# A change to a kernel

A Trainium2 kernel in Tile for eight cores. Each change is traced through the code before it is run; then its result is given, and at the end why.

## The inputs

From the reference program:

~~~python
kernel_name = 'mk_prb_d2_jaxref_r8_2739e7'
~~~

The reference program's inputs, by name, type and shape, before any split over the cores:

~~~text
L0_attn_hidden_states: bfloat16 [4, 512, 256]
L0_attn_w_qkv: bfloat16 [768, 256]
L0_attn_b_qkv: bfloat16 [768]
L0_attn_w_out: bfloat16 [256, 256]
L0_attn_b_out: bfloat16 [256]
L0_ffn_gate_weight: bfloat16 [16, 256]
L0_ffn_w_gate: bfloat16 [16, 256, 176]
L0_ffn_w_up: bfloat16 [16, 256, 176]
L0_ffn_w_down: bfloat16 [16, 176, 256]
L0_ffn_ws_gate: bfloat16 [256, 352]
L0_ffn_ws_up: bfloat16 [256, 352]
L0_ffn_ws_down: bfloat16 [352, 256]
L1_attn_w_qkv: bfloat16 [384, 256]
L1_attn_b_qkv: bfloat16 [384]
L1_attn_w_out: bfloat16 [256, 256]
L1_attn_b_out: bfloat16 [256]
L1_ffn_W1: bfloat16 [7, 256, 256]
L1_ffn_Wg: bfloat16 [7, 256, 256]
L1_ffn_W2: bfloat16 [7, 256, 256]
L1_ffn_Ws1: bfloat16 [256, 256]
L1_ffn_Wsg: bfloat16 [256, 256]
L1_ffn_Ws2: bfloat16 [256, 256]
L1_ffn_gate_w: bfloat16 [256, 7]
L1_ffn_gate_b: bfloat16 [7]
L1_ffn_biases: bfloat16 [7]
~~~

## The kernel

This version passes the check below.

~~~python
from contextlib import ExitStack
import concourse.bass as bass
from concourse import mybir
from concourse.libnrt import (
    PhysicalAddress,
    get_dma_mask_from_physical,
    logical_to_physical_core_id,
)
F32 = mybir.dt.float32
BF16 = mybir.dt.bfloat16
U8 = mybir.dt.uint8
I32 = mybir.dt.int32
F16 = mybir.dt.float16
ALU = mybir.AluOpType
ACTF = mybir.ActivationFunctionType
AX = mybir.AxisListType
ET = mybir.EngineType
GROUPS = [list(range(8))]
EPS = 1e-5
OFF = 72.0
DEN_MAX = 1.0e34
def input_shard_spec():
    return {"L0_attn_hidden_states": (("core_a", "core_b"), None, None)}
def _route(arm, rank):
    phys = logical_to_physical_core_id(arm.logical - arm.logical % 8 + rank)
    pa = PhysicalAddress.from_phys(phys)
    return pa, get_dma_mask_from_physical(arm.pa.phys, phys)
def kernel(tc, ins, outs):
    with ExitStack() as es:
        _build(tc, ins, outs, es)
def _build(tc, ins, outs, es):
    nc = tc.nc
    cst = es.enter_context(tc.sbuf_pool(name="cst", bufs=1))
    wk = es.enter_context(tc.sbuf_pool(name="wk", bufs=2))
    ps = es.enter_context(tc.psum_pool(name="ps", bufs=1))
    es.enter_context(tc.manual_schedule(engines={ET.PE, ET.DVE, ET.Activation}))
    def st(shape, dt, name):
        return cst.tile(shape, dt, name=name, tag=name)
    def psum_t(shape, dt=F32):
        return ps.tile(shape, dt, name="pt", tag="t", bufs=1)
    def psum_m(shape, dt=F32):
        return ps.tile(shape, dt, name="pm", tag="m", bufs=1)
    def psum_b(shape, dt=F32):
        return ps.tile(shape, dt, name="pb", tag="accb", bufs=1)
    def psum_s(shape, dt=F32):
        return ps.tile(shape, dt, name="pss", tag="s", bufs=2)
    mm = nc.tensor.matmul
    peer = st([128, 2, 2, 128], F16, "peer")
    gat = st([128, 7, 2, 256], BF16, "gat")
    cc = es.enter_context(tc.collective(replica_groups=GROUPS, shared_outs=[peer[:], gat[:]], sems=3))
    recv0, recv1, rv = cc.sems
    dr = es.enter_context(tc.tile_pool(name="dr", bufs=1, space=bass.MemoryType.DRAM))
    V, S, G, T = nc.vector, nc.scalar, nc.gpsimd, nc.tensor
    half = nc.sync.partition_id() % 2
    x_in = ins["L0_attn_hidden_states"]
    xa = st([128, 4, 256], BF16, "xa")
    for i, off in ((0, half * 256), (1, 256 - half * 256)):
        nc.sync.dma_start(
            out=xa[:, 2 * i : 2 * i + 2, :],
            in_=x_in[0, bass.ds(off, 256), :].rearrange("(t p) h -> p t h", p=128),
        )
    wq0 = st([128, 6, 256], BF16, "wq0")
    S.dma_start(out=wq0[:], in_=ins["L0_attn_w_qkv"].rearrange("(c p) h -> p c h", p=128))
    b0row = st([128, 128], BF16, "b0row")
    V.memset(b0row[:], 0.0)
    S.dma_start(out=b0row[0:6, :], in_=ins["L0_attn_b_qkv"].rearrange("(c p) -> c p", p=128))
    wsg = st([128, 2, 352], BF16, "wsg")
    wsu = st([128, 2, 352], BF16, "wsu")
    wsd = st([128, 3, 256], BF16, "wsd")
    nc.sync.dma_start(out=wsg[:], in_=ins["L0_ffn_ws_gate"].rearrange("(k p) f -> p k f", p=128))
    nc.sync.dma_start(out=wsu[:], in_=ins["L0_ffn_ws_up"].rearrange("(k p) f -> p k f", p=128))
    gw0 = st([16, 256], BF16, "gw0")
    nc.sync.dma_start(out=gw0[:], in_=ins["L0_ffn_gate_weight"][:, :])
    wo0 = st([128, 2, 256], BF16, "wo0")
    nc.sync.dma_start(out=wo0[:], in_=ins["L0_attn_w_out"].rearrange("(c p) h -> p c h", p=128))
    bo0 = st([128, 256], BF16, "bo0")
    nc.sync.dma_start(out=bo0[:], in_=ins["L0_attn_b_out"][:].partition_broadcast(128))
    wg = st([128, 2, 16, 176], BF16, "wg")
    wu = st([128, 2, 16, 176], BF16, "wu")
    wd = st([128, 22, 256], BF16, "wd")
    wd_v = ins["L0_ffn_w_down"].rearrange("e f h -> (e f) h").rearrange("(c p) h -> p c h", p=128)
    eb = (0, 3, 8, 12, 16)
    cb = (0, 4, 11, 16, 22)
    for i in range(4):
        e0, e1 = eb[i : i + 2]
        for dst, name in ((wg, "L0_ffn_w_gate"), (wu, "L0_ffn_w_up")):
            for k in range(2):
                nc.sync.dma_start(
                    out=dst[:, k, e0:e1, :],
                    in_=ins[name][e0:e1, 128 * k : 128 * k + 128, :].rearrange("e p f -> p e f"),
                )
        if i == 0:
            nc.sync.dma_start(
                out=wsd[:, 0:2, :], in_=ins["L0_ffn_ws_down"][0:256, :].rearrange("(c p) h -> p c h", p=128)
            )
            nc.sync.dma_start(out=wsd[0:96, 2, :], in_=ins["L0_ffn_ws_down"][256:352, :])
        c0, c1 = cb[i : i + 2]
        nc.sync.dma_start(out=wd[:, c0:c1, :], in_=wd_v[:, c0:c1, :])
        if i == 1:
            w1q = st([128, 3, 256], BF16, "w1q")
            nc.sync.dma_start(out=w1q[:], in_=ins["L1_attn_w_qkv"].rearrange("(c p) h -> p c h", p=128))
    w1o = st([128, 2, 256], BF16, "w1o")
    nc.sync.dma_start(out=w1o[:], in_=ins["L1_attn_w_out"].rearrange("(c p) h -> p c h", p=128))
    gw1 = st([128, 2, 7], BF16, "gw1")
    nc.sync.dma_start(out=gw1[:], in_=ins["L1_ffn_gate_w"].rearrange("(k p) e -> p k e", p=128))
    brow = st([128, 4, 32], BF16, "brow")
    bo1 = st([128, 256], BF16, "bo1")
    bv1 = st([128, 64], BF16, "bv1")
    gb1 = st([128, 7], BF16, "gb1")
    bs1 = st([128, 7], BF16, "bs1")
    V.memset(brow[:], 0.0)
    b1 = ins["L1_attn_b_qkv"][:]
    for a in range(2):
        nc.sync.dma_start(
            out=brow[4 * a : 4 * a + 4, :, 0:8],
            in_=b1[128 * a : 128 * a + 128].rearrange("(r j d) -> j r d", r=4, j=4),
        )
    nc.sync.dma_start(out=brow[8:10, :, 0:8], in_=b1[256:320].rearrange("(a r d) -> a r d", a=2, r=4))
    nc.sync.dma_start(out=gb1[:], in_=ins["L1_ffn_gate_b"][:].partition_broadcast(128))
    nc.sync.dma_start(out=bs1[:], in_=ins["L1_ffn_biases"][:].partition_broadcast(128))
    nc.sync.dma_start(out=bv1[:], in_=b1[320:384].partition_broadcast(128))
    W1 = st([128, 8, 2, 256], BF16, "W1")
    Wg = st([128, 8, 2, 256], BF16, "Wg")
    W2 = st([128, 8, 2, 256], BF16, "W2")
    for dst, name in ((W1, "L1_ffn_Ws1"), (Wg, "L1_ffn_Wsg"), (W2, "L1_ffn_Ws2")):
        nc.sync.dma_start(out=dst[:, 7, :, :], in_=ins[name].rearrange("(k p) f -> p k f", p=128))
    for dst, name in ((W1, "L1_ffn_W1"), (Wg, "L1_ffn_Wg"), (W2, "L1_ffn_W2")):
        nc.sync.dma_start(out=dst[:, 0:7, :, :], in_=ins[name].rearrange("e (k p) f -> p e k f", p=128))
    nc.sync.dma_start(out=bo1[:], in_=ins["L1_attn_b_out"][:].partition_broadcast(128))
    id32 = st([128, 128], F32, "id32")
    id16 = st([128, 128], F16, "id16")
    idb = st([128, 128], BF16, "idb")
    idm = st([128, 128], BF16, "idm")
    def ident(t, v):
        G.memset(t[:], 0.0)
        G.affine_select(
            out=t[:], in_=t[:], compare_op=ALU.not_equal, fill=v, base=0, pattern=[[-1, 128]], channel_multiplier=1
        )
    ident(id16, 1.0)
    ident(idb, 1.0)
    ident(id32, 1.0)
    nhalf = st([128, 2], F32, "nhalf")
    V.memset(nhalf[:], -0.5)
    ve = [st([128, 2], F32, f"ve{i}") for i in range(2)]
    col8 = st([128, 1], F32, "col8")
    Wz = st([128, 2, 128], F16, "Wz")
    V.memset(Wz[:], 0.0)
    Wz1 = st([128, 2, 128], BF16, "Wz1")
    V.memset(Wz1[:], 0.0)
    ones8 = st([128, 128], BF16, "ones8")
    V.memset(ones8[:], 0.0)
    V.memset(ones8[:].rearrange("p (r e) -> p r e", r=4)[:, :, 0:8], 1.0)
    bd = st([128, 4, 32], BF16, "bd")
    def bn(src, t, stt, i):
        V.bn_stats(stt[:, i, :], src[:, t, :])
    def rstd(i, c=slice(0, 2)):
        V.tensor_scalar(ve[i][:, c], mv[i][:, c, 1], EPS, None, ALU.add)
        G.tensor_tensor(rs[i][:, c], ve[i][:, c], nhalf[:, c], ALU.pow)
    def norm_to(dst, src, mv, rs, t, i):
        V.tensor_scalar(dst[:, t, :], src[:, t, :], mv[:, i, 0:1], rs[:, i : i + 1], ALU.subtract, ALU.mult)
    xn = st([128, 4, 256], F16, "xn")
    xn32 = st([128, 2, 256], F32, "xn32")
    xnT = st([128, 2, 512], F16, "xnT")
    xnT32 = st([128, 2, 256], F32, "xnT32")
    A = st([128, 2, 256], F16, "A")
    woT = st([128, 2, 256], BF16, "woT")
    M0 = st([128, 2, 256], F16, "M0")
    kb = st([128, 2], F32, "kb")
    rb0 = st([128, 256], F32, "rb0")
    b0c = st([128, 6], BF16, "b0c")
    gT0 = st([128, 2, 16], F32, "gT0")
    tmpT = st([128, 2, 256], F16, "tmpT")
    xr = st([128, 2, 256], F32, "xr")
    stt = [st([128, 2, 6], F32, f"stt{i}") for i in range(2)]
    mv = [st([128, 2, 2], F32, f"mv{i}") for i in range(2)]
    rs = [st([128, 2], F32, f"rs{i}") for i in range(2)]
    nmr = st([128, 2], F32, "nmr")
    pa = psum_m([128, 2, 256])
    for h1 in range(2):
        for o in range(2):
            mm(pa[:, h1, :], wq0[:, o, 128 * h1 : 128 * h1 + 128], wq0[:, 2 + o, :], start=o == 0, stop=o == 1)
    pb0 = psum_b([128, 6])
    mm(pb0[:], b0row[:], idb[:, 0:6], start=True, stop=True)
    bn(xa, 0, stt[0], 0)
    bn(xa, 1, stt[0], 1)
    V.bn_aggr(mv[0][:, 0, :], stt[0][:, 0, :])
    V.bn_aggr(mv[0][:, 1, :], stt[0][:, 1, :])
    rstd(0)
    V.tensor_reduce(col8[:], id32[:, 8::32], AX.X, ALU.add)
    bn(xa, 2, stt[1], 0)
    S.copy(A[:], pa[:])
    norm_to(xn, xa, mv[0], rs[0], 0, 0)
    norm_to(xn, xa, mv[0], rs[0], 1, 1)
    V.scalar_tensor_tensor(nmr[:], mv[0][:, :, 0], -1.0, rs[0][:], ALU.mult, ALU.mult)
    V.tensor_copy(b0c[:], pb0[:])
    for t in range(2):
        S.activation(xn32[:, t, :], xa[:, t, :], ACTF.Identity, bias=nmr[:, t : t + 1], scale=rs[0][:, t : t + 1])
    bn(xa, 3, stt[1], 1)
    V.bn_aggr(mv[1][:, 0, :], stt[1][:, 0, :])
    V.bn_aggr(mv[1][:, 1, :], stt[1][:, 1, :])
    rstd(1)
    S.preload_act_table(ACTF.Exp)
    sel = st([128, 2816], F16, "sel")
    for lo, hi in ((0, 768), (768, 1792), (1792, 2816)):
        v = sel[:, lo:hi]
        G.memset(v, 1.0)
        G.affine_select(
            out=v, in_=v, compare_op=ALU.is_ge, fill=0.0, base=lo, pattern=[[1, hi - lo]], channel_multiplier=-176
        )
        G.affine_select(
            out=v, in_=v, compare_op=ALU.is_ge, fill=0.0, base=175 - lo, pattern=[[-1, hi - lo]],
            channel_multiplier=176,
        )
    bdsel = st([128, 4, 32], BF16, "bdsel")
    G.memset(bdsel[:], 0.0)
    for r in range(4):
        G.memset(bdsel[32 * r : 32 * r + 1, r, :], 1.0)
    offc = st([128, 1], F32, "offc")
    ident(idm, 1.0 / 64)
    mpad = [st([128, 4, 128], BF16, f"mpad{i}") for i in range(2)]
    for t in mpad:
        G.memset(t[:], 0.0)
    wqp = st([128, 2, 8, 128], BF16, "wqp")
    G.memset(wqp[:], 0.0)
    wkp = st([128, 2, 2, 128], BF16, "wkp")
    G.memset(wkp[:], 0.0)
    vp = st([128, 4, 8, 9], BF16, "vp")
    G.memset(vp[:], 1.0)
    kM = st([128, 2, 4, 512], F16, "kM")
    G.memset(kM[:], 0.0)
    ksM = st([128, 2, 4, 128], F16, "ksM")
    G.memset(ksM[:], 0.0)
    def x_transposes(hv):
        pt = psum_t([128, 2, 2, 128], F16)
        for t in range(2):
            for k in range(2):
                T.transpose(pt[:, k, t, :], xn[:, 2 * hv + t, 128 * k : 128 * k + 128], id16[:])
        V.tensor_copy(xnT[:, :, 256 * hv : 256 * hv + 256], pt[:].rearrange("p k t c -> p k (t c)"))
    def transpose2(dst, src, psum, cp):
        pt = psum([128, 2, 2, 128], BF16)
        for oc in range(2):
            for k in range(2):
                T.transpose(pt[:, k, oc, :], src[:, oc, 128 * k : 128 * k + 128], idb[:])
        cp(dst[:], pt[:].rearrange("p k o c -> p k (o c)"))
    x_transposes(0)
    pkb = psum_b([128, 2])
    for h2 in range(2):
        for o in range(2):
            mm(pkb[:, h2 : h2 + 1], wq0[:, 2 + o, 128 * h2 : 128 * h2 + 128], b0c[:, o : o + 1], start=o == 0, stop=o == 1)
    V.tensor_scalar(kb[:], pkb[:], 1.0 / 16, None, ALU.mult)
    ptm = psum_m([128, 2, 256])
    for h2 in range(2):
        for h1 in range(2):
            mm(ptm[:, h2, :], A[:, h1, 128 * h2 : 128 * h2 + 128], xnT[:, h1, 0:256], start=h1 == 0, stop=h1 == 1)
    norm_to(xn, xa, mv[1], rs[1], 2, 0)
    norm_to(xn, xa, mv[1], rs[1], 3, 1)
    for h2 in range(2):
        V.tensor_scalar(tmpT[:, h2, :], ptm[:, h2, :], 1.0 / 16, kb[:, h2 : h2 + 1], ALU.mult, ALU.add)
    x_transposes(1)
    def gate_w():
        pt = psum_t([128, 2, 128])
        for qt in range(2):
            mm(pt[:, qt, :], Wz[:, qt, :], id16[:], start=True, stop=True)
        V.tensor_copy(WT0[:], pt[:].rearrange("p q c -> p (q c)"))
    def m0_mm():
        pm_ = psum_t([128, 2, 256])
        for h1 in range(2):
            for o in range(2):
                mm(pm_[:, h1, :], wq0[:, 4 + o, 128 * h1 : 128 * h1 + 128], woT[:, o, :], start=o == 0, stop=o == 1)
        S.copy(M0[:], pm_[:])
    def rb_mm():
        pb = psum_t([128, 256])
        for o in range(2):
            mm(pb[:], b0c[:, 4 + o : 5 + o].to_broadcast([128, 128]), woT[:, o, :], start=o == 0, stop=o == 1)
        V.tensor_tensor(rb0[:], pb[:], bo0[:], ALU.add)
        for t in range(2):
            G.tensor_tensor(xr[:, t, :], xa[:, t, :], rb0[:], ALU.add)
    PT0 = st([128, 4, 256], F16, "PT0")
    ctxT0 = st([128, 2, 256], F16, "ctxT0")
    def pt_trans(qt):
        pt = psum_t([128, 4, 128], F16)
        for kt in range(4):
            T.transpose(pt[:, kt, :], P0[:, qt, 128 * kt : 128 * kt + 128], id16[:])
        S.copy(PT0[:, :, 128 * qt : 128 * qt + 128], pt[:])
    def ctx_mm():
        pt = psum_t([128, 2, 256])
        for h in range(2):
            for kt in range(4):
                mm(pt[:, h, :], xn[:, kt, 128 * h : 128 * h + 128], PT0[:, kt, :], start=kt == 0, stop=kt == 3)
        S.copy(ctxT0[:], pt[:])
    def up_mm(s, wgate, wup, cols, rhs, tok):
        for which, w in ((0, wgate), (1, wup)):
            for ci, (c, n) in enumerate(cols):
                for k in range(2):
                    mm(s[0:n, which, ci, tok], w(k, c, n), rhs(k), start=k == 0, stop=k == 1)
    wgf = wg[:].rearrange("p k e f -> p k (e f)")
    wuf = wu[:].rearrange("p k e f -> p k (e f)")
    acc0 = [None, None]
    st0 = [False, False]
    pairs = {}
    def acc_of(qt):
        if acc0[qt] is None:
            acc0[qt] = ps.tile([128, 256], F32, name=f"acc0{qt}", tag=("acc", "accb")[qt], bufs=1)
        return acc0[qt]
    def att_out():
        for qt in range(2):
            for h in range(2):
                mm(acc_of(qt)[:], ctxT0[:, h, 128 * qt : 128 * qt + 128], M0[:, h, :],
                   start=not st0[qt], stop=False, skip_group_check=True)
                st0[qt] = True
    def up0(i):
        s = psum_s([128, 2, 2, 256])
        if i < 2:
            cols = [(0, 128), (128, 128)] if i == 0 else [(256, 96)]
            wa, wb_ = (lambda k, c, n: wsg[:, k, c : c + n]), (lambda k, c, n: wsu[:, k, c : c + n])
        else:
            c = 256 * (i - 2)
            cols = [(c, 128), (c + 128, 128)]
            wa, wb_ = (lambda k, c, n: wgf[:, k, c : c + n]), (lambda k, c, n: wuf[:, k, c : c + n])
        up_mm(s, wa, wb_, cols, lambda k: xnT[:, k, 0:256], slice(0, 256))
        n, nn = cols[0][1], len(cols)
        if i < 2:
            sl = wk.tile([128, 2, 256], F32, name="sl2", tag="e1th", bufs=2)
            S.activation(sl[0:n, 0:nn, :], s[0:n, 0, 0:nn, :], ACTF.Tanh, scale=0.5)
        else:
            sl = wk.tile([128, 2, 256], F16, name="sl", tag="e0sl", bufs=3)
            S.activation(sl[0:n, 0:nn, :], s[0:n, 0, 0:nn, :], ACTF.Silu)
        pairs[i] = (s, sl, n, nn)
    def t0(i):
        s, sl, n, nn = pairs[i]
        t = wk.tile([128, 2, 256], F16, name="tt", tag="e0tt", bufs=5)
        if i < 2:
            w = wk.tile([128, 2, 256], F32, name="w2", tag="e1w", bufs=2)
            V.scalar_tensor_tensor(
                w[0:n, 0:nn, :], sl[0:n, 0:nn, :], 1.0, s[0:n, 0, 0:nn, :], ALU.add, ALU.mult
            )
            sl = w
        V.tensor_tensor(t[0:n, 0:nn, :], s[0:n, 1, 0:nn, :], sl[0:n, 0:nn, :], ALU.mult)
        pairs[i] = t
    def wb0(i):
        wb = psum_m([128, 2, 256])
        for ci in range(2):
            c = 256 * (i - 2) + 128 * ci
            mm(wb[:, ci, :], sel[:, c : c + 128], WT0[:], start=True, stop=True)
        a = wk.tile([128, 2, 256], F16, name="aa", tag="e0aa", bufs=11)
        V.tensor_tensor(a[:], wb[:], pairs[i][:], ALU.mult)
        pairs[i] = a
    def down0(i, qt, last=False):
        if i == 0:
            ch = [(wsd[:, 0, :], 128), (wsd[:, 1, :], 128)]
        elif i == 1:
            ch = [(wsd[0:96, 2, :], 96)]
        else:
            ch = [(wd[:, 2 * i - 4, :], 128), (wd[:, 2 * i - 3, :], 128)]
        for ci, (w, n) in enumerate(ch):
            mm(acc_of(qt)[:], pairs[i][0:n, ci, 128 * qt : 128 * qt + 128], w,
               start=not st0[qt], stop=last and ci == len(ch) - 1, skip_group_check=True)
            st0[qt] = True
    wv1 = st([128, 2, 64], BF16, "wv1")
    bq1 = st([128, 8], F32, "bq1")
    bk1 = st([128, 2], F32, "bk1")
    w1oT = st([128, 2, 256], BF16, "w1oT")
    ones1 = st([128, 1], BF16, "ones1")
    V.memset(ones1[:], 1.0)
    gw1f = st([128, 2, 7], F32, "gw1f")
    def prep_q():
        pt = psum_t([128, 2, 3, 128], BF16)
        for k in range(2):
            for oc in range(3):
                T.transpose(pt[:, k, oc, :], w1q[:, oc, 128 * k : 128 * k + 128], idb[:])
        for k in range(2):
            for a in range(2):
                S.copy(
                    wqp[:, k, 4 * a : 4 * a + 4, :].rearrange("p j (r e) -> p j r e", r=4)[:, :, :, 0:8],
                    pt[:, k, a, :].rearrange("p (r j d) -> p j r d", r=4, j=4),
                )
            S.copy(
                wkp[:, k, :, :].rearrange("p a (r e) -> p a r e", r=4)[:, :, :, 0:8],
                pt[:, k, 2, 0:64].rearrange("p (a r d) -> p a r d", a=2, r=4),
            )
        S.copy(wv1[:], pt[:, :, 2, 64:128])
    def prep_b():
        pt = psum_t([128, 10])
        mm(pt[:], brow[:].rearrange("p r e -> p (r e)"), idb[:, 0:10], start=True, stop=True)
        V.tensor_copy(bq1[:], pt[:, 0:8])
        V.scalar_tensor_tensor(bk1[:], col8[:].to_broadcast([128, 2]), 64.0, pt[:, 8:10], ALU.mult, ALU.add)
        V.tensor_copy(gw1f[:], gw1[:])
        V.tensor_scalar(offc[:], col8[:], -OFF * 8.0 ** 0.5 / 64, None, ALU.mult)
        G.tensor_scalar(W2[:, 7, :, :], W2[:, 7, :, :], 0.5, None, ALU.mult)
    def prep_bd():
        pt = psum_t([128, 128])
        mm(pt[:], ones8[:], bdsel[:].rearrange("p r e -> p (r e)"), start=True, stop=True)
        V.tensor_copy(bd[:].rearrange("p r e -> p (r e)"), pt[:])
    up0(0)
    up0(1)
    t0(0)
    pg = psum_t([128, 2, 16], BF16)
    for k in range(2):
        T.transpose(pg[:, k, :], gw0[:, 128 * k : 128 * k + 128], idb[0:16, 0:16])
    V.tensor_copy(gT0[:], pg[:])
    p32 = psum_m([128, 2, 2, 128], F32)
    for t in range(2):
        for k in range(2):
            T.transpose(p32[:, k, t, :], xn32[:, t, 128 * k : 128 * k + 128], id32[:])
    S.copy(xnT32[:], p32[:].rearrange("p k t c -> p k (t c)"))
    P0 = st([128, 2, 512], F16, "P0")
    nm0 = st([128, 2], F32, "nm0")
    sm0 = st([128, 2], F32, "sm0")
    psc = [psum_b([128, 512]), psum_t([128, 512])]
    for qt in range(2):
        for k in range(2):
            mm(psc[qt][:], tmpT[:, k, 128 * qt : 128 * qt + 128], xnT[:, k, :], start=k == 0, stop=k == 1)
    t0(1)
    for qt in range(2):
        V.tensor_reduce(nm0[:, qt : qt + 1], psc[qt][:], AX.X, ALU.max, negate=True)
        S.activation(P0[:, qt, :], psc[qt][:], ACTF.Exp, bias=nm0[:, qt : qt + 1], accum_out=sm0[:, qt : qt + 1])
    plg = psum_m([128, 2, 16])
    for qt in range(2):
        for k in range(2):
            mm(plg[:, qt, :], xnT32[:, k, 128 * qt : 128 * qt + 128], gT0[:, k, :], start=k == 0, stop=k == 1)
    lg0 = st([128, 2, 16], F32, "lg0")
    mx0 = st([128, 2, 8], F32, "mx0")
    ng0 = st([128, 2], F32, "ng0")
    sg0 = st([128, 2], F32, "sg0")
    ex0 = st([128, 2, 16], F32, "ex0")
    Wt0 = st([128, 2, 16], F32, "Wt0")
    WT0 = st([128, 256], F16, "WT0")
    V.tensor_copy(lg0[:], plg[:])
    for qt in range(2):
        V.max(mx0[:, qt, :], lg0[:, qt, :])
    V.tensor_scalar(ng0[:], mx0[:, :, 0], -1.0, None, ALU.mult)
    for qt in range(2):
        S.activation(ex0[:, qt, :], lg0[:, qt, :], ACTF.Exp, bias=ng0[:, qt : qt + 1], accum_out=sg0[:, qt : qt + 1])
    S.preload_act_table(ACTF.Silu)
    V.reciprocal(sm0[:], sm0[:])
    for qt in range(2):
        V.tensor_scalar(P0[:, qt, :], P0[:, qt, :], sm0[:, qt : qt + 1], None, ALU.mult)
    V.reciprocal(sg0[:], sg0[:])
    for qt in range(2):
        V.scalar_tensor_tensor(Wt0[:, qt, :], lg0[:, qt, :], mx0[:, qt, 3:4], ex0[:, qt, :], ALU.is_ge, ALU.mult)
        V.tensor_scalar(Wz[:, qt, 0:16], Wt0[:, qt, :], sg0[:, qt : qt + 1], None, ALU.mult)
    NP = 13
    HOLD = 6
    def prep_sd():
        G.tensor_scalar(wsd[:, 0:2, :], wsd[:, 0:2, :], 0.5, None, ALU.mult)
        G.tensor_scalar(wsd[0:96, 2, :], wsd[0:96, 2, :], 0.5, None, ALU.mult)
    prep_sd()
    extra = {
        2: [lambda: transpose2(woT, wo0, psum_b, S.copy)],
        3: [gate_w],
        4: [lambda: pt_trans(0)],
        5: [lambda: pt_trans(1)],
        6: [m0_mm],
        7: [ctx_mm],
        8: [rb_mm, att_out],
        9: [prep_q],
        10: [prep_b],
        11: [prep_bd, lambda: transpose2(w1oT, w1o, psum_t, S.copy)],
    }
    for i in range(2, NP):
        up0(i)
        for f in extra.get(i, []):
            f()
        if i - 1 >= 3:
            wb0(i - 1)
        if i == 4:
            wb0(2)
        t0(i)
        if i == 3:
            down0(0, 0)
            down0(0, 1)
            down0(1, 0)
            down0(1, 1)
        if i == 5:
            down0(2, 0)
            down0(2, 1)
        if i - 2 >= 3:
            down0(i - 2, 0)
            if i - 2 < HOLD:
                down0(i - 2, 1)
    wb0(NP - 1)
    down0(NP - 2, 0)
    for i in range(HOLD, HOLD + 2):
        down0(i, 1)
    down0(NP - 1, 0, last=True)
    x1 = st([128, 2, 256], F32, "x1")
    y32 = st([128, 2, 256], F32, "y32")
    yT32 = st([128, 2, 2, 128], F32, "yT32")
    yT = st([128, 2, 2, 128], F16, "yT")
    qT = st([128, 2, 4, 256], F16, "qT")
    kT = st([128, 2, 512], F16, "kT")
    SC = 8.0 ** -0.5
    post = {}
    turn = [0]
    def nb(shape, dt=F32):
        turn[0] = (turn[0] + 1) % 3
        return (psum_m, psum_b, psum_t)[turn[0]](shape, dt)
    def x1_stats(t):
        V.tensor_tensor(x1[:, t, :], acc0[t][:], xr[:, t, :], ALU.add)
        bn(x1, t, stt[0], t)
        V.bn_aggr(mv[0][:, t, :], stt[0][:, t, :])
        rstd(0, slice(t, t + 1))
    def y_norm(t):
        V.tensor_scalar(y32[:, t, :], x1[:, t, :], mv[0][:, t, 0:1], rs[0][:, t : t + 1], ALU.subtract, ALU.mult)
        G.tensor_tensor(x1[:, t, :], x1[:, t, :], bo1[:], ALU.add)
    def y_trans(t, cp):
        pt = psum_m([128, 2, 128], F32)
        for k in range(2):
            T.transpose(pt[:, k, :], y32[:, t, 128 * k : 128 * k + 128], id32[:])
        cp(yT[:, t, :, :], pt[:])
        S.copy(yT32[:, t, :, :], pt[:])
    def send(t, dst, sem):
        for arm in tc.SwitchCoreId([ET.Pool], n=128):
            pa_, mask = _route(arm, (arm.logical % 8) ^ 1)
            cc.remote_dma(dst, yT[:, t, :, :], remote_sem=sem, pid=pa_.pnc, routing_id=pa_.rid, dma_engine_mask=mask)
    def q_proj(t, a, psum, eng):
        pq = psum([128, 4, 128])
        for j in range(4):
            for k in range(2):
                mm(pq[:, j, :], wqp[:, k, 4 * a + j, :], yT[:, t, k, :], start=k == 0, stop=k == 1)
        dst = qT[:, a, :, 128 * t : 128 * t + 128]
        if eng is V:
            V.tensor_tensor(dst, pq[:], bq1[:, 4 * a : 4 * a + 4].unsqueeze(2).to_broadcast([128, 4, 128]), ALU.add)
        else:
            for j in range(4):
                S.activation(dst[:, j, :], pq[:, j, :], ACTF.Identity, bias=bq1[:, 4 * a + j : 4 * a + j + 1])
    sq = st([128, 2, 512], BF16, "sq")
    nw = st([128, 2, 128], F32, "nw")
    mk = st([128, 2, 128], U8, "mk")
    ks = st([128, 2, 128], F16, "ks")
    bdm = bd[:].rearrange("p r e -> p (r e)")
    def blk(b):
        return slice(128 * b, 128 * b + 128)
    def k_mm(src, t, b, psum, eng):
        p = psum([128, 2, 128])
        for a in range(2):
            for k in range(2):
                mm(p[:, a, :], wkp[:, k, a, :], src[:, t, k, :], start=k == 0, stop=k == 1)
        for a in range(2):
            S.activation(sq[:, a, blk(b)], p[:, a, :], ACTF.Square, bias=bk1[:, a : a + 1])
        if eng is V:
            V.tensor_tensor(kT[:, :, blk(b)], p[:], bk1[:].unsqueeze(2).to_broadcast([128, 2, 128]), ALU.add)
        else:
            for a in range(2):
                S.activation(kT[:, a, blk(b)], p[:, a, :], ACTF.Identity, bias=bk1[:, a : a + 1])
    def challenge(b, psum):
        pn = psum([128, 2, 128])
        for a in range(2):
            mm(pn[:, a, :], bdm, sq[:, a, blk(b)], start=True, stop=True)
        if b == 0:
            S.copy(nw[:], pn[:])
            S.copy(ks[:], kT[:, :, blk(0)])
            return
        V.tensor_tensor(mk[:], pn[:], nw[:], ALU.is_ge)
        V.copy_predicated(ks[:], mk[:], kT[:, :, blk(b)])
        if b < 3:
            V.tensor_tensor(nw[:], pn[:], nw[:], ALU.max)
    def v_proj(src, hv, psum):
        p = psum([128, 2, 64])
        for t in range(2):
            for k in range(2):
                mm(p[:, t, :], src[:, t, k, :], wv1[:, k, :], start=k == 0, stop=k == 1)
        V.tensor_tensor(
            vp[:, 2 * hv : 2 * hv + 2, :, 0:8], p[:].rearrange("p t (g d) -> p t g d", g=8),
            bv1[:].rearrange("p (g d) -> p g d", g=8).unsqueeze(1).to_broadcast([128, 2, 8, 8]), ALU.add,
        )
    lg1 = st([128, 2, 7], F32, "lg1")
    ex1 = st([128, 2, 7], F32, "ex1")
    ng1 = st([128, 2], F32, "ng1")
    s1 = st([128, 2], F32, "s1")
    pr1 = st([128, 2, 7], F32, "pr1")
    bp1 = st([128, 2, 8], F32, "bp1")
    mx1 = st([128, 2, 8], F32, "mx1")
    w1s = st([128, 2], F32, "w1s")
    Wt1 = st([128, 2, 7], F32, "Wt1")
    G.memset(bp1[:], -1.0e30)
    def gate1_a(psum):
        plg = psum([128, 2, 8])
        for qt in range(2):
            for k in range(2):
                mm(plg[:, qt, 0:7], yT32[:, qt, k, :], gw1f[:, k, :], start=k == 0, stop=k == 1)
        V.tensor_tensor(lg1[:], plg[:, :, 0:7], gb1[:].unsqueeze(1).to_broadcast([128, 2, 7]), ALU.add)
        V.tensor_reduce(ng1[:], lg1[:], AX.X, ALU.max, negate=True)
        for qt in range(2):
            S.activation(ex1[:, qt, :], lg1[:, qt, :], ACTF.Exp, bias=ng1[:, qt : qt + 1], accum_out=s1[:, qt : qt + 1])
    def gate1_b():
        V.reciprocal(s1[:], s1[:])
        for qt in range(2):
            V.tensor_scalar(pr1[:, qt, :], ex1[:, qt, :], s1[:, qt : qt + 1], None, ALU.mult)
        V.tensor_tensor(bp1[:, :, 0:7], pr1[:], bs1[:].unsqueeze(1).to_broadcast([128, 2, 7]), ALU.add)
        for qt in range(2):
            V.max(mx1[:, qt, :], bp1[:, qt, :])
            V.scalar_tensor_tensor(
                Wt1[:, qt, :], bp1[:, qt, 0:7], mx1[:, qt, 2:3], pr1[:, qt, :], ALU.is_ge, ALU.mult,
                accum_out=w1s[:, qt : qt + 1],
            )
        V.reciprocal(w1s[:], w1s[:])
        for qt in range(2):
            V.tensor_scalar(Wz1[:, qt, 0:7], Wt1[:, qt, :], w1s[:, qt : qt + 1], 0.5, ALU.mult, ALU.mult)
    started = [False]
    accs = [None]
    tt1 = {}
    def tt_of(e):
        if e not in tt1:
            tt1[e] = wk.tile([128, 2, 256], BF16, name="tt1", tag="e0aa", bufs=11)
        return tt1[e]
    ups = {}
    WT1 = st([8, 256], BF16, "WT1")
    WB1 = st([128, 7, 256], BF16, "WB1")
    def up1_mm(e, toks):
        if e not in ups:
            ups[e] = psum_s([128, 2, 2, 256])
        for t in toks:
            up_mm(
                ups[e], lambda k, c, n: W1[:, e, k, c : c + n], lambda k, c, n: Wg[:, e, k, c : c + n],
                [(0, 128), (128, 128)], (lambda k: yT[:, :, k, :]) if t is None else (lambda k: yT[:, t, k, :]),
                slice(0, 256) if t is None else slice(128 * t, 128 * t + 128),
            )
    def act1(e):
        s = ups[e]
        sl = wk.tile([128, 2, 256], F32, name="th", tag="e1th", bufs=2)
        S.activation(sl[:], s[:, 0, :, :], ACTF.Silu)
        V.scalar_tensor_tensor(tt_of(e)[:], sl[:], 2.0, s[:, 1, :, :], ALU.mult, ALU.mult)
    def half1(n, e, ci):
        s = nb([128, 2, 256])
        for which, wt in ((0, W1), (1, Wg)):
            for k in range(2):
                mm(s[:, which, :], wt[:, e, k, 128 * ci : 128 * ci + 128], yT[:, :, k, :], start=k == 0, stop=k == 1)
        def rest():
            th = wk.tile([128, 256], F32, name="thh", tag="e1thh", bufs=2)
            w = wk.tile([128, 256], F32, name="wh", tag="e1wh", bufs=2)
            S.activation(th[:], s[:, 0, :], ACTF.Tanh, scale=0.5)
            V.scalar_tensor_tensor(w[:], th[:], 1.0, s[:, 0, :], ALU.add, ALU.mult)
            V.tensor_tensor(tt_of(e)[:, ci, :], s[:, 1, :], w[:], ALU.mult)
            if ci == 1:
                mul1(e)
        post.setdefault(n + 1, []).append(rest)
    def wb1(psum):
        pt = psum([128, 2, 128])
        for qt in range(2):
            mm(pt[:, qt, :], Wz1[:, qt, :], idb[:], start=True, stop=True)
        V.tensor_copy(WT1[:], pt[0:8, :, :].rearrange("p q c -> p (q c)"))
        wdr = dr.tile([8, 256], BF16, name="wdr")
        nc.sync.dma_start(out=wdr[:], in_=WT1[:])
        nc.sync.dma_start(
            out=WB1[:].rearrange("p e t -> p (e t)"),
            in_=wdr[0:7, :].rearrange("e t -> (e t)").partition_broadcast(128),
        )
    a1s = {}
    def mul1(e):
        if e < 7:
            G.tensor_tensor(tt1[e][:], tt1[e][:], WB1[:, e, :].unsqueeze(1).to_broadcast([128, 2, 256]), ALU.mult)
        a1s[e] = tt1[e][:]
    def down1(e, last=False):
        if accs[0] is None:
            accs[0] = ps.tile([128, 2, 256], F32, name="acc1", tag="acc", bufs=1)
        for ci in range(2):
            for qt in range(2):
                mm(accs[0][:, qt, :], a1s[e][:, ci, 128 * qt : 128 * qt + 128], W2[:, e, ci, :],
                   start=not started[0], stop=last and ci == 1 and qt == 1, skip_group_check=True)
                started[0] = True
    units = [(0, 0), (0, 1), (1, 0), (1, 1)]
    PTs = {}
    sps = {}
    avs = {}
    ctx1 = st([128, 2, 256], F16, "ctx1")
    ctxT = st([128, 2, 2, 128], F16, "ctxT")
    rcs = st([128, 8, 2, 4], F32, "rcs")
    rm = st([128, 2], F32, "rm")
    xo = st([128, 2, 256], BF16, "xo")
    def max_first(r):
        p = nb([128, 4, 128])
        for j in range(4):
            mm(p[:, j, :], qT[32 * r : 32 * r + 32, 0, j, 0:128], ks[32 * r : 32 * r + 32, 0, :], start=True, stop=True)
        V.tensor_reduce(mpad[0][:, :, 32 * r + 8], p[:], AX.X, ALU.max, negate=True)
    def max_part(u, j):
        qt, a = units[u]
        p = nb([128, 4, 128])
        mm(p[:], qT[:, a, j, 128 * qt : 128 * qt + 128], ksM[:, a, :, :], start=True, stop=True)
        V.tensor_reduce(mpad[u % 2][:, j, 8::32], p[:], AX.X, ALU.max, negate=True)
    def mask_k(hv, rs_):
        for r in rs_:
            pr = slice(32 * r, 32 * r + 32)
            G.tensor_copy(kM[pr, :, r, 256 * hv : 256 * hv + 256], kT[pr, :, 256 * hv : 256 * hv + 256])
    def mask_ks():
        for r in range(4):
            pr = slice(32 * r, 32 * r + 32)
            G.tensor_copy(ksM[pr, :, r, :], ks[pr, :, :])
    def shift_add(u, pr, off):
        qt, a = units[u]
        pt = nb([128, 4, 128])
        for j in range(4):
            mm(pt[:, j, :], mpad[u % 2][:, j, :], idm[:], start=True, stop=True)
        qv = qT[pr, a, :, 128 * qt : 128 * qt + 128]
        if off:
            V.scalar_tensor_tensor(qv, pt[pr], offc[pr, 0:1], qv, ALU.add, ALU.add)
        else:
            V.tensor_tensor(qv, pt[pr], qv, ALU.add)
    def st_mm(n):
        st_, kt = divmod(n, 4)
        u, rp = divmod(st_, 2)
        qt, a = units[u]
        if kt == 0:
            PTs[st_] = wk.tile([128, 4, 2, 4, 128], BF16, name="PT", tag="PT", bufs=2)
        p = psum_s([128, 2, 512])
        for ri in range(2):
            r = 2 * rp + ri
            pr = slice(64 * rp, 64 * rp + 64) if u == 0 else slice(0, 128)
            mm(p[:, ri, :], kM[pr, a, r, blk(kt)], qT[pr, a, :, 128 * qt : 128 * qt + 128], start=True, stop=True)
        sps[n] = p
    def exp(n):
        S.activation(
            PTs[n // 4][:, n % 4, :, :, :], sps.pop(n)[:].rearrange("p r (j q) -> p r j q", j=4), ACTF.Exp, scale=SC
        )
    def av(s, ri):
        u, rp = divmod(s, 2)
        a = units[u][1]
        if ri == 0:
            avs[s] = nb([128, 2, 4, 9])
        for j in range(4):
            for kt in range(4):
                mm(avs[s][:, ri, j, :], PTs[s][:, kt, ri, j, :], vp[:, kt, 4 * a + 2 * rp + ri, :],
                   start=kt == 0, stop=kt == 3)
    def av_fin(s):
        u, rp = divmod(s, 2)
        qt, a = units[u]
        pt = avs.pop(s)
        rc = rcs[:, s, :, :]
        V.reciprocal(rc, pt[:, :, :, 8])
        g0 = 4 * a + 2 * rp
        dst = ctx1[:, qt, 32 * g0 : 32 * g0 + 64].rearrange("p (r j d) -> p r j d", r=2, j=4)
        V.tensor_tensor(dst, pt[:, :, :, 0:8], rc.unsqueeze(3).to_broadcast([128, 2, 4, 8]), ALU.mult)
    def warm(n):
        p = ps.tile([128, 512], F32, name="wrm", tag="acc", bufs=1)
        for i in range(n):
            mm(p[:], idb[:], W1[:, 7, :, :], start=True, stop=True)
    def moe_add():
        for qt in range(2):
            V.tensor_tensor(x1[:, qt, :], accs[0][:, qt, :], x1[:, qt, :], ALU.add)
    po = {}
    def out_t(qt):
        pt = nb([128, 2, 128], F16)
        for k in range(2):
            T.transpose(pt[:, k, :], ctx1[:, qt, 128 * k : 128 * k + 128], id16[:])
        V.tensor_copy(ctxT[:, qt, :, :], pt[:])
    def out_mm(qt):
        po[qt] = nb([128, 256])
        for k in range(2):
            mm(po[qt][:], ctxT[:, qt, k, :], w1oT[:, k, :], start=k == 0, stop=k == 1)
    def out_add(qt):
        V.tensor_tensor(xo[:, qt, :], po.pop(qt)[:], x1[:, qt, :], ALU.add)
    x1_stats(0)
    for i in range(HOLD + 2, NP):
        down0(i, 1, last=i == NP - 1)
    y_norm(0)
    y_trans(0, S.copy)
    send(0, peer[:, 0, :, :], recv0)
    x1_stats(1)
    k_mm(yT, 0, 0, psum_b, S)
    q_proj(0, 0, psum_t, S)
    warm(1)
    y_norm(1)
    y_trans(1, V.tensor_copy)
    send(1, peer[:, 1, :, :], recv1)
    cc.wait_inc(recv0, 16, acquire=[peer[:, 0, :, :]])
    cc.wait_inc(recv1, 16, acquire=[peer[:, 1, :, :]])
    challenge(0, psum_b)
    k_mm(yT, 1, 1, psum_t, V)
    mask_k(0, range(4))
    challenge(1, psum_b)
    up1_mm(7, [None])
    act1(7)
    k_mm(peer, 0, 2, psum_m, V)
    v_proj(yT, 0, psum_t)
    challenge(2, psum_b)
    up1_mm(0, [None])
    k_mm(peer, 1, 3, psum_m, V)
    challenge(3, psum_b)
    mask_k(1, range(2))
    mask_ks()
    mask_k(1, range(2, 4))
    act1(0)
    S.preload_act_table(ACTF.Exp)
    warm(2)
    max_first(0)
    max_first(1)
    q_proj(0, 1, nb, S)
    warm(2)
    shift_add(0, slice(0, 64), True)
    warm(2)
    v_proj(peer, 1, nb)
    mul1(7)
    allp = slice(0, 128)
    fill = {
        0: [lambda n: max_first(2), lambda n: max_first(3)],
        1: [lambda n: shift_add(0, slice(64, 128), True), lambda n: gate1_a(nb)],
        2: [lambda n: max_part(1, 0), lambda n: gate1_b()],
        3: [lambda n: max_part(1, 1), lambda n: wb1(nb), lambda n: mul1(0)],
        4: [lambda n: max_part(1, 2), lambda n: down1(7)],
        5: [lambda n: max_part(1, 3), lambda n: q_proj(1, 0, nb, V)],
        6: [lambda n: shift_add(1, allp, True)],
        7: [lambda n: q_proj(1, 1, nb, V)],
        8: [lambda n: max_part(2, 0), lambda n: half1(n, 1, 0)],
        9: [lambda n: max_part(2, 1)],
        10: [lambda n: half1(n, 1, 1)],
        11: [lambda n: max_part(2, 2)],
        12: [lambda n: max_part(2, 3), lambda n: half1(n, 2, 0)],
        13: [lambda n: shift_add(2, allp, True)],
        14: [lambda n: half1(n, 2, 1)],
        15: [lambda n: half1(n, 3, 0)],
        16: [lambda n: max_part(3, 0), lambda n: down1(0)],
        17: [lambda n: half1(n, 3, 1)],
        18: [lambda n: max_part(3, 1), lambda n: down1(1)],
        19: [lambda n: half1(n, 4, 0)],
        20: [lambda n: max_part(3, 2)],
        21: [lambda n: half1(n, 4, 1), lambda n: max_part(3, 3)],
        22: [lambda n: shift_add(3, allp, True), lambda n: down1(2)],
        23: [lambda n: half1(n, 5, 0)],
        24: [lambda n: half1(n, 5, 1), lambda n: down1(3)],
        25: [lambda n: out_t(0)],
        26: [lambda n: half1(n, 6, 0)],
        27: [lambda n: half1(n, 6, 1), lambda n: down1(4)],
        28: [lambda n: down1(5)],
        30: [lambda n: out_mm(0)],
        31: [lambda n: down1(6, last=True), lambda n: moe_add(), lambda n: out_add(0)],
    }
    st_mm(0)
    for n in range(32):
        exp(n)
        if n < 31:
            st_mm(n + 1)
        for f in post.get(n, []):
            f()
        if n >= 4 and n % 4 in (1, 2):
            av(n // 4 - 1, n % 4 - 1)
            if n % 4 == 2:
                av_fin(n // 4 - 1)
        for f in fill.get(n, []):
            f(n)
        if n == 31:
            V.tensor_reduce(rm[:, 0:1], rcs[:, 0:7, :, :].rearrange("p s r j -> p (s r j)"), AX.X, ALU.min)
    av(7, 0)
    av(7, 1)
    av_fin(7)
    out_t(1)
    f01 = st([128, 2], BF16, "f01")
    fi = st([1, 1], I32, "fi")
    V.tensor_reduce(rm[:, 1:2], rcs[:, 7, :, :].rearrange("p r j -> p (r j)"), AX.X, ALU.min)
    V.tensor_scalar(f01[:], rm[:], 1.0 / DEN_MAX, None, ALU.is_lt)
    pf = nb([1, 2])
    mm(pf[:], ones1[:], f01[:], start=True, stop=True)
    out_mm(1)
    with nc.allow_low_precision("counts of at most 256"):
        V.tensor_reduce(fi[:], pf[:], AX.X, ALU.add)
    out_add(1)
    bad = nc.values_load(
        fi[:], engines=(ET.PE, ET.DVE, ET.Activation, ET.Pool, ET.SP), min_val=0, max_val=256
    )
    with tc.If(bad > 0, preferred_fallthrough_block=False):
        for u in range(4):
            qt, a = units[u]
            for r in range(4):
                for jp in range(2):
                    p = psum_s([128, 2, 512])
                    for ji in range(2):
                        j = 2 * jp + ji
                        mm(p[:, ji, :], qT[32 * r : 32 * r + 32, a, j, 128 * qt : 128 * qt + 128],
                           kT[32 * r : 32 * r + 32, a, :], start=True, stop=True)
                    V.tensor_reduce(mpad[u % 2][:, 2 * jp : 2 * jp + 2, 32 * r + 8], p[:], AX.X, ALU.max, negate=True)
            shift_add(u, allp, False)
            for s in (2 * u, 2 * u + 1):
                for n in range(4 * s, 4 * s + 4):
                    st_mm(n)
                    exp(n)
                av(s, 0)
                av(s, 1)
                av_fin(s)
            if u % 2:
                out_t(qt)
                out_mm(qt)
                out_add(qt)
    ov = outs[0].rearrange("b s h -> (b s) h").rearrange("(r t p) h -> p r t h", t=2, p=128)
    for arm in tc.SwitchCoreId([ET.Pool, ET.SP], n=128):
        r = arm.logical % 8
        if r == 0:
            cc.wait_entry_barrier(synchronizes=[gat[:]])
            nc.sync.dma_start(out=ov[:, 0, :, :], in_=xo[:])
            n = 0
            for o in range(1, 8):
                src = logical_to_physical_core_id(arm.logical + o)
                n += bin(get_dma_mask_from_physical(src, arm.pa.phys)).count("1")
            cc.wait_inc(rv, n, acquire=[gat[:]])
            nc.sync.dma_start(out=ov[:, 1:8, :, :], in_=gat[:])
        else:
            pa_, mask = _route(arm, 0)
            cc.remote_dma(gat[:, r - 1, :, :], xo[:], remote_sem=rv, pid=pa_.pnc, routing_id=pa_.rid, dma_engine_mask=mask)
~~~

## The check

Each version is built for the chip and then run in the instruction-level simulator with its race detector on. The run must end, and the outputs must be finite and agree with the reference within bounds. A version can fail by a data race, a semaphore race, a deadlock, NaN or inf, wrong values, a read of memory that it has not written, or a refusal by the build. The simulator fills memory that was never written with NaN and refuses most reads of bytes that still belong to an earlier tile. Tile gives a tile its slot at its first write; tiles of one tag take their slots in the order in which the code first writes them, while other ready work may be reordered; a deadlock over slots is found when the kernel is built. The race detector takes semaphore waits and drains, with what follows from them, as order. Queue order serves between TensorE's matmuls and transposes, except in the row-tile case below; on another engine it does not order a compute instruction's write after an earlier compute instruction's read, whatever the distance. It also counts as data races, when nothing orders them, two engines on one PSUM bank and 32-partition quadrant, reads included; two matmuls from different row tiles of one tiling mode into one bank and quadrant; and two Pool instructions in which different Q7 cores both read or both write the same 16 partitions, the cores being counted from each operand's start partition. A wait on an engine's compute instruction covers its earlier compute instructions. Most reads of SBUF or PSUM bytes last written under another tensor's name are refused, padding included.

## Change 1, to the kernel above

~~~diff
--- before.py
+++ after.py
@@ -227,9 +227,7 @@
     vp = st([128, 4, 8, 9], BF16, "vp")
     G.memset(vp[:], 1.0)
     kM = st([128, 2, 4, 512], F16, "kM")
-    G.memset(kM[:], 0.0)
     ksM = st([128, 2, 4, 128], F16, "ksM")
-    G.memset(ksM[:], 0.0)
     def x_transposes(hv):
         pt = psum_t([128, 2, 2, 128], F16)
         for t in range(2):
@@ -386,7 +384,6 @@
         V.scalar_tensor_tensor(bk1[:], col8[:].to_broadcast([128, 2]), 64.0, pt[:, 8:10], ALU.mult, ALU.add)
         V.tensor_copy(gw1f[:], gw1[:])
         V.tensor_scalar(offc[:], col8[:], -OFF * 8.0 ** 0.5 / 64, None, ALU.mult)
-        G.tensor_scalar(W2[:, 7, :, :], W2[:, 7, :, :], 0.5, None, ALU.mult)
     def prep_bd():
         pt = psum_t([128, 128])
         mm(pt[:], ones8[:], bdsel[:].rearrange("p r e -> p (r e)"), start=True, stop=True)
@@ -448,7 +445,7 @@
     extra = {
         2: [lambda: transpose2(woT, wo0, psum_b, S.copy)],
         3: [gate_w],
-        4: [lambda: pt_trans(0)],
+        4: [lambda: pt_trans(0), lambda: G.memset(kM[:], 0.0), lambda: G.memset(ksM[:], 0.0)],
         5: [lambda: pt_trans(1)],
         6: [m0_mm],
         7: [ctx_mm],
@@ -574,13 +571,16 @@
     w1s = st([128, 2], F32, "w1s")
     Wt1 = st([128, 2, 7], F32, "Wt1")
     G.memset(bp1[:], -1.0e30)
-    def gate1_a(psum):
-        plg = psum([128, 2, 8])
-        for qt in range(2):
-            for k in range(2):
-                mm(plg[:, qt, 0:7], yT32[:, qt, k, :], gw1f[:, k, :], start=k == 0, stop=k == 1)
-        V.tensor_tensor(lg1[:], plg[:, :, 0:7], gb1[:].unsqueeze(1).to_broadcast([128, 2, 7]), ALU.add)
+    lgp = []
+    def gate1_mm(qt, psum):
+        if qt == 0:
+            lgp.append(psum([128, 2, 8]))
+        for k in range(2):
+            mm(lgp[0][:, qt, 0:7], yT32[:, qt, k, :], gw1f[:, k, :], start=k == 0, stop=k == 1)
+    def gate1_lg():
+        V.tensor_tensor(lg1[:], lgp[0][:, :, 0:7], gb1[:].unsqueeze(1).to_broadcast([128, 2, 7]), ALU.add)
         V.tensor_reduce(ng1[:], lg1[:], AX.X, ALU.max, negate=True)
+    def gate1_exp():
         for qt in range(2):
             S.activation(ex1[:, qt, :], lg1[:, qt, :], ACTF.Exp, bias=ng1[:, qt : qt + 1], accum_out=s1[:, qt : qt + 1])
     def gate1_b():
@@ -588,12 +588,15 @@
         for qt in range(2):
             V.tensor_scalar(pr1[:, qt, :], ex1[:, qt, :], s1[:, qt : qt + 1], None, ALU.mult)
         V.tensor_tensor(bp1[:, :, 0:7], pr1[:], bs1[:].unsqueeze(1).to_broadcast([128, 2, 7]), ALU.add)
+    def gate1_c():
         for qt in range(2):
             V.max(mx1[:, qt, :], bp1[:, qt, :])
+        for qt in range(2):
             V.scalar_tensor_tensor(
                 Wt1[:, qt, :], bp1[:, qt, 0:7], mx1[:, qt, 2:3], pr1[:, qt, :], ALU.is_ge, ALU.mult,
                 accum_out=w1s[:, qt : qt + 1],
             )
+    def gate1_d():
         V.reciprocal(w1s[:], w1s[:])
         for qt in range(2):
             V.tensor_scalar(Wz1[:, qt, 0:7], Wt1[:, qt, :], w1s[:, qt : qt + 1], 0.5, ALU.mult, ALU.mult)
@@ -618,9 +621,11 @@
             )
     def act1(e):
         s = ups[e]
-        sl = wk.tile([128, 2, 256], F32, name="th", tag="e1th", bufs=2)
+        sl = wk.tile([128, 2, 256], BF16, name="sl7", tag="sl7", bufs=1)
+        up = wk.tile([128, 2, 256], BF16, name="up7", tag="up7", bufs=1)
         S.activation(sl[:], s[:, 0, :, :], ACTF.Silu)
-        V.scalar_tensor_tensor(tt_of(e)[:], sl[:], 2.0, s[:, 1, :, :], ALU.mult, ALU.mult)
+        S.copy(up[:], s[:, 1, :, :])
+        G.tensor_tensor(tt_of(e)[:], sl[:], up[:], ALU.mult)
     def half1(n, e, ci):
         s = nb([128, 2, 256])
         for which, wt in ((0, W1), (1, Wg)):
@@ -767,60 +772,61 @@
     challenge(0, psum_b)
     k_mm(yT, 1, 1, psum_t, V)
     mask_k(0, range(4))
+    k_mm(peer, 0, 2, psum_m, V)
     challenge(1, psum_b)
+    challenge(2, psum_t)
     up1_mm(7, [None])
-    act1(7)
-    k_mm(peer, 0, 2, psum_m, V)
-    v_proj(yT, 0, psum_t)
-    challenge(2, psum_b)
-    up1_mm(0, [None])
     k_mm(peer, 1, 3, psum_m, V)
     challenge(3, psum_b)
+    act1(7)
+    S.preload_act_table(ACTF.Exp)
     mask_k(1, range(2))
     mask_ks()
     mask_k(1, range(2, 4))
-    act1(0)
-    S.preload_act_table(ACTF.Exp)
-    warm(2)
+    gate1_mm(0, psum_t)
+    gate1_mm(1, None)
     max_first(0)
     max_first(1)
-    q_proj(0, 1, nb, S)
+    gate1_lg()
+    gate1_exp()
+    q_proj(0, 1, psum_t, S)
     warm(2)
     shift_add(0, slice(0, 64), True)
-    warm(2)
-    v_proj(peer, 1, nb)
+    v_proj(yT, 0, psum_t)
+    v_proj(peer, 1, psum_t)
+    warm(1)
     mul1(7)
     allp = slice(0, 128)
     fill = {
-        0: [lambda n: max_first(2), lambda n: max_first(3)],
-        1: [lambda n: shift_add(0, slice(64, 128), True), lambda n: gate1_a(nb)],
-        2: [lambda n: max_part(1, 0), lambda n: gate1_b()],
-        3: [lambda n: max_part(1, 1), lambda n: wb1(nb), lambda n: mul1(0)],
-        4: [lambda n: max_part(1, 2), lambda n: down1(7)],
-        5: [lambda n: max_part(1, 3), lambda n: q_proj(1, 0, nb, V)],
-        6: [lambda n: shift_add(1, allp, True)],
-        7: [lambda n: q_proj(1, 1, nb, V)],
-        8: [lambda n: max_part(2, 0), lambda n: half1(n, 1, 0)],
-        9: [lambda n: max_part(2, 1)],
-        10: [lambda n: half1(n, 1, 1)],
-        11: [lambda n: max_part(2, 2)],
-        12: [lambda n: max_part(2, 3), lambda n: half1(n, 2, 0)],
-        13: [lambda n: shift_add(2, allp, True)],
-        14: [lambda n: half1(n, 2, 1)],
-        15: [lambda n: half1(n, 3, 0)],
-        16: [lambda n: max_part(3, 0), lambda n: down1(0)],
-        17: [lambda n: half1(n, 3, 1)],
-        18: [lambda n: max_part(3, 1), lambda n: down1(1)],
-        19: [lambda n: half1(n, 4, 0)],
-        20: [lambda n: max_part(3, 2)],
-        21: [lambda n: half1(n, 4, 1), lambda n: max_part(3, 3)],
-        22: [lambda n: shift_add(3, allp, True), lambda n: down1(2)],
-        23: [lambda n: half1(n, 5, 0)],
-        24: [lambda n: half1(n, 5, 1), lambda n: down1(3)],
-        25: [lambda n: out_t(0)],
-        26: [lambda n: half1(n, 6, 0)],
+        0: [lambda n: max_first(2), lambda n: max_first(3), lambda n: warm(2)],
+        1: [lambda n: shift_add(0, slice(64, 128), True), lambda n: warm(2)],
+        2: [lambda n: max_part(1, 0), lambda n: gate1_b(), lambda n: warm(1)],
+        3: [lambda n: max_part(1, 1), lambda n: gate1_c(), lambda n: warm(1)],
+        4: [lambda n: max_part(1, 2), lambda n: gate1_d(), lambda n: q_proj(1, 0, nb, V)],
+        5: [lambda n: max_part(1, 3), lambda n: down1(7)],
+        6: [lambda n: shift_add(1, allp, True), lambda n: wb1(nb)],
+        7: [lambda n: q_proj(1, 1, nb, V), lambda n: half1(n, 0, 0)],
+        8: [lambda n: max_part(2, 0)],
+        9: [lambda n: half1(n, 0, 1)],
+        10: [lambda n: max_part(2, 1)],
+        11: [lambda n: half1(n, 1, 0)],
+        12: [lambda n: max_part(2, 2), lambda n: max_part(2, 3)],
+        13: [lambda n: half1(n, 1, 1)],
+        14: [lambda n: shift_add(2, allp, True)],
+        15: [lambda n: half1(n, 2, 0)],
+        16: [lambda n: max_part(3, 0), lambda n: half1(n, 2, 1)],
+        17: [lambda n: down1(0)],
+        18: [lambda n: max_part(3, 1), lambda n: half1(n, 3, 0)],
+        19: [lambda n: down1(1)],
+        20: [lambda n: max_part(3, 2), lambda n: half1(n, 3, 1)],
+        21: [lambda n: max_part(3, 3)],
+        22: [lambda n: shift_add(3, allp, True), lambda n: half1(n, 4, 0)],
+        23: [lambda n: half1(n, 4, 1), lambda n: down1(2)],
+        24: [lambda n: half1(n, 5, 0)],
+        25: [lambda n: half1(n, 5, 1), lambda n: down1(3)],
+        26: [lambda n: half1(n, 6, 0), lambda n: out_t(0)],
         27: [lambda n: half1(n, 6, 1), lambda n: down1(4)],
-        28: [lambda n: down1(5)],
+        29: [lambda n: down1(5)],
         30: [lambda n: out_mm(0)],
         31: [lambda n: down1(6, last=True), lambda n: moe_add(), lambda n: out_add(0)],
     }
~~~

### Trace

1. Hunks in order.
 - The `kM` and `ksM` zero fills leave the early Pool block and reappear as lambdas under `extra[4]`.
 - The halving of `W2[:, 7]` leaves `prep_b`.
 - `gate1_a` splits into `gate1_mm`, `gate1_lg` and `gate1_exp`, and its PSUM tile is kept in `lgp`. `gate1_b` splits into b, c and d.
 - `act1` gets bf16 tiles `sl7` and `up7` (one buffer each) and a Pool multiply.
 - The section after `challenge(0, psum_b)` is reordered, with PSUM tag t chosen anew for some calls. The `fill` table is rewritten, and expert 0 goes through `half1`.

2. Do the fills still precede every use of `kM` and `ksM`? At i = 4 the loop runs `G.memset(kM[:], 0.0)`. The first later writers are `mask_k(0, range(4))` and `mask_ks()`, also on Pool, and the first reader is `st_mm(0)`. The overlap with the copies is tracked by tile, so Tile emits the dependencies. The bytes are the same as before.

3. Does the factor two still balance for expert 7? Before, `act1` computed 2·silu·up and `W2[:, 7]` was halved. Now `G.tensor_tensor(tt_of(e)[:], sl[:], up[:], ALU.mult)` gives silu·up and the weight stays whole. For expert 0, `half1` gives (tanh+1)·g·up, which is 2·silu·up, and `gate1_d` keeps `0.5`. The values balance.

4. Are the new operands of `act1` legal? `sl7` and `up7` are in SBUF, written by ScalarE from PSUM, and read by Pool. The Trainium skill's PSUM page bars GpSimd from PSUM, and no Pool operand lies there. `act1` is called only for e = 7, so one buffer of each tag serves. 1 KiB per partition each is small growth.

5. Do `WB1` and `a1s` exist before use? `wb1(nb)` is at n = 6. `half1(7, 0, 0)` posts to 8 and `half1(9, 0, 1)` posts to 10, where `mul1(0)` reads `WB1`; `down1(0)` is at 17. Middle: expert 3 is posted at 19 and 21, with `down1(3)` at 25. Last: expert 6 is posted at 27 and 28, with `down1(6)` at 31. `gate1_d` at 4 precedes `wb1` at 6. The table is ordered.

6. Does any `warm` fall after the accumulator takes tag `acc`? The last `warm` is at n = 3. `down1(7)` at n = 5 first writes `acc1`. That tag is clean.

7. Tags of the reordered head, traced tile by tile.
 - `challenge(0, psum_b)` is read by `S.copy(nw[:], pn[:])`.
 - `k_mm(yT, 1, 1, psum_t, V)` is read inside the call, as is `k_mm(peer, 0, 2, psum_m, V)`.
 - `challenge(1, psum_b)` and `challenge(2, psum_t)` are each read inside the call by `V.tensor_tensor(mk[:], pn[:], nw[:], ALU.is_ge)`.
 - `up1_mm(7, [None])` takes one s tile, read by `act1(7)`.
 - `k_mm(peer, 1, 3, psum_m, V)` and `challenge(3, psum_b)` close within themselves too.
 - `gate1_mm(0, psum_t)` appends `psum([128, 2, 8])` to `lgp`: a tile of tag t, `bufs=1`. No reader is in that call. `gate1_mm(1, None)` writes its second half.

8. Which tags do the next `nb` calls draw? `turn = [0]`, and `nb` sets `turn[0] = (turn[0] + 1) % 3`, then picks from `(psum_m, psum_b, psum_t)`. No `nb` call runs before this point: `y_trans`, `k_mm`, `q_proj(0, 0, psum_t, S)`, `challenge` and `gate1_mm` all name their pool. `max_first(0)` sets turn to 1 and takes `psum_b`, tag accb. `max_first(1)` sets turn to 2 and takes `psum_t`, tag t.

9. Is the t slot free at `max_first(1)`? Its occupant is `lgp[0]`. The only reader of that tile is `V.tensor_tensor(lg1[:], lgp[0][:, :, 0:7], ...)` in `gate1_lg()`, and the code reads
 `max_first(0)`, `max_first(1)`, `gate1_lg()`, `gate1_exp()`.
 So the slot's release depends on a VectorE instruction written after both `max_first` calls.

10. Can VectorE reach `gate1_lg` first? `tc.manual_schedule(engines={ET.PE, ET.DVE, ET.Activation})` names PE, DVE and Activation, so their order is the written one. The written DVE order is: the reduce of `max_first(0)`, the reduce of `max_first(1)` (`V.tensor_reduce(mpad[0][:, :, 32 * r + 8], p[:], ...)`), then the `lg1` add. The second reduce reads `p`, written by the matmuls of `max_first(1)`. Those matmuls are the first write of the new t tile and need the slot that the `lg1` add releases.

11. The cycle in full: the PE matmul of `max_first(1)` waits for the release of `lgp[0]`; that release waits for the DVE add in `gate1_lg`; the add stands behind the DVE reduce of `max_first(1)`; that reduce waits for the PE matmul. With one buffer there is no second slot. The earlier form did not have it, because `gate1_a(nb)` allocated, wrote and read the tile inside one call. Serving `max_first(1)` from another tag would need a different `turn` count, and step 8 fixes it at 2.

12. Remaining places, briefly. After `max_first(1)`, `q_proj(0, 1, psum_t, S)` and the two `v_proj` calls on tag t each read their tile inside the call. In the loop, `half1` and `av` hold a tile into the next trip. At n = 9, `av` takes one and `half1(9, 0, 1)` a second, and n = 10 starts with the post. At n = 25 there are again two, then the post at 26. At n = 7, `q_proj(1, 1, nb, V)` and `half1` take two, and the post comes first at 8. None of these wraps three draws onto a live tile. Only the head fails.

13. Weighing: the arithmetic, Pool operands, gate ordering and late table hold. The t-tag cycle lies on every schedule that keeps the written PE and DVE order, and slot cycles are found at build, ahead of any simulated race or value check. The remaining doubt is whether manual scheduling leaves DVE some freedom to move the `lg1` add forward; the printed lines point the other way. The forecast is a deadlock over the single slot of tag t, between `lgp[0]` and the tile of `max_first(1)`.

Verdict before the run: it deadlocks (chance of passing: 4 in 100).

### Result

The version deadlocked.

~~~text
concourse.bass_interp.DeadlockException: Deadlock detected!
Tile pt_1159 (needed by I-1160, InstMatmult from kernel.py::679) is waiting for a slot of tag 't' of pool 'ps' (bufs=1); all of that tag's slots are held by pt_1148.
If the tiles on a line above must be live at the same time, raise bufs= for their tag or give some of them another tag.
Core 0, ins I-1161, InstMatmult from kernel.py::679 deadlocked waiting for instruction I-1160, InstMatmult from kernel.py::679 to start in instruction I-1161
Core 0, ins I-1162, InstMatmult from kernel.py::679 deadlocked waiting for instruction I-1160, InstMatmult from kernel.py::679 to start in instruction I-1162
Core 0, ins I-1164, InstTensorReduce from kernel.py::680 deadlocked waiting for instruction I-1161, InstMatmult from kernel.py::679 to complete in instruction I-1164
Core 0, ins I-1164, InstTensorReduce from kernel.py::680 deadlocked waiting for instruction I-1163, InstMatmult from kernel.py::679 to complete in instruction I-1164
Core 0, ins I-1164, InstTensorReduce from kernel.py::680 deadlocked waiting for instruction I-1162, Inst
~~~

## Trying a fix

Steps 9 to 11 found it: `pt_1148` is `lgp[0]`, `pt_1159` the tile of `max_first(1)`, I-1160 its first matmul at line 679, I-1164 its reduce at line 680. The message is cut before any line for the `lg1` add. Written order must put that add before `max_first(1)`.

~~~diff
--- before.py
+++ after.py
@@ -787,6 +787,6 @@
     gate1_mm(1, None)
     max_first(0)
+    gate1_lg()
     max_first(1)
-    gate1_lg()
     gate1_exp()
     q_proj(0, 1, psum_t, S)
~~~

The `lg1` add now follows only the reduce of `max_first(0)`, on tag accb, and the four gate matmuls, so tag t is released before `max_first(1)` needs it. The `nb` draws keep their tags and no tile is added. Held `half1` and `av` tiles never fill all three tags. A hidden fault could be the new Pool multiply of `act1` beside the partition-offset copies of `mask_k`; the base already mixes such shapes in its `bdsel` fills, so passing is likelier. Chance of passing: 83 in 100.

The patched version passed the check.

The run confirms that the moved `gate1_lg()` breaks the cycle; the patched version was not run on a chip. The patch cures the fault and keeps the split. Two words are too strong. "must put that add before": `gate1_mm(0, psum_m)` would also avoid tag t, untested. "follows only the reduce": earlier VectorE work also precedes the add.

## Why change 1 failed

The rule comes from the code and the message: here the one-buffer slot is released by the last reader of its tile, and under `tc.manual_schedule` that reader, on an engine that the schedule names, must not stand behind an instruction that waits for the slot's next writer. The kernel before the change was protected because `gate1_a` allocated, wrote and read this tile inside one call, so no other draw could come between the write and the read.

On a chip. The build stops while the instructions are being ordered, so no program exists and nothing reaches a chip.

The trace in hindsight. Steps 8 to 11 decided it and hold: the count of `turn`, the sole reader of `lgp[0]`, and the VectorE order that closes the cycle. Recounted: 1 KiB per partition for each new bf16 tile; `wb1` at 6 before `mul1(0)` at 10; expert 3 posted at 19 and 21; expert 6 at 27 and 28. The doubt in step 13, whether VectorE could take the `lg1` add early, is settled: the build found the deadlock. Step 12 forecast no further slot fault, and the patched version, which differs only in the place of `gate1_lg()`, agrees.

To carry over. When a helper that allocates, writes and reads a one-buffer PSUM tile is split in parts, count which tag every draw between the write and the read takes, rotating helpers included. Under a manual schedule the last use of the old tile of a one-buffer tag must not stand, directly or through other instructions, behind anything that waits for the first write of the next tile of that tag; another free tag also avoids the cycle.
